# Transformer layer with causal attention and gated feed-forward in parallel

A Trainium2 kernel in raw Bass, and a series of changes to it. Each change is traced through the code, then its result is given.

Tiles of 128 rows are normalised on the vector engine and transposed through PE, and then 64 attention units, each a head pair with one long and one short query block, run in three score batches apiece. The gate and up products of the feed-forward are spread between those batches by `gate_up_plan`, with results leaving through a ring of three PSUM banks and the hidden blocks stored to `h_sc`. Softmax weights go ACT to `pr`, by DMA transpose to `pt`, and back to PE three units later. GpSimd converts three chunks of `wdres` during attention; after it, the rest of `wdres` and `wpj_b` are filled from late buffers by ACT and GpSimd, and PE accumulates down and output projections in `ps_dn` across all eight banks. Every order between engines is an explicit semaphore count.

## The inputs

The reference program's inputs, by name, type and shape:

~~~text
L0_attn_x: float32 [8, 2048, 1024]
L0_attn_W_attn: float32 [1024, 3072]
L0_attn_b_attn: float32 [3072]
L0_attn_W_proj: float32 [1024, 1024]
L0_attn_b_proj: float32 [1024]
L0_attn_temperature: float32 [1]
L0_ffn_w_gate: int32 [3072, 1024]
L0_ffn_w_up: int32 [3072, 1024]
L0_ffn_w_down: int32 [1024, 3072]
~~~

## The kernel

This version passes the check below. Parts that the changes do not touch are left out, as marked.

~~~python
import contextlib
import math
import numpy as np
import ml_dtypes
import concourse.bass as bass
import concourse.mybir as mybir
from concourse.bass_utils import run_bass_kernel_spmd
from concourse.alu_op_type import AluOpType
F32 = mybir.dt.float32
BF16 = mybir.dt.bfloat16
I32 = mybir.dt.int32
AF = mybir.ActivationFunctionType
AX = mybir.AxisListType
BF = ml_dtypes.bfloat16
C = 1024
H = 16
HID = 3072
DC = C // 128
HCN = HID // 128
HCP = HCN // 2
NHP = H // 2
VW = 65
VS = 16 * 2 * VW
NU = 8 * NHP
LAG = 3
NF_ATT = 92
SEMS = (
    "l_id", "l_const", "l_x0", "l_x1", "l_x2", "l_x3", "l_wv0", "l_wv1", "l_wv2", "l_wv3", "l_wq", "l_st",
    "l_bp", "l_lw0", "l_lw1", "l_lw2", "s_h0", "s_h1", "s_h2", "s_h3",
    "l_ta0", "l_ta1", "l_ta2", "l_tb0", "l_tb1", "l_tb2", "l_yt0", "l_yt1",
    "l_hb0", "l_hb1", "l_hc", "l_xr0", "l_xr1", "s_out0", "s_out1",
    "g_set", "g_th", "g_s", "g_gu", "g_wq", "g_wd", "g_lw", "g_xr",
    "v_t", "v_cbq", "v_ln", "v_xn", "v_mx", "v_rc", "v_y", "v_h", "v_out",
    "a_sd", "a_xe", "a_cv", "a_cq", "a_v", "a_k", "a_e", "a_th", "a_g", "a_yb", "a_lw", "a_t",
    "p_xT", "p_v", "p_qk", "p_s", "p_av", "p_g", "p_u", "p_d", "p_dl",
)
NT = 16
NTB = 4
NF = NTB * HCN
def unit_of(n):
    p, x = divmod(n, 8)
    return p, x, x if p % 2 == 0 else 7 - x
def y_block(p, tt):
    j = tt if tt < 8 else 15 - tt
    x = j if p % 2 == 0 else 7 - j
    return 2 * x + (1 if tt < 8 else 0)
def batch_of(k):
    n, b = divmod(k, 3)
    j = unit_of(n)[2]
    if b == 0:
        return n, 15 - j, 0, 1024
    if b == 1:
        return n, 15 - j, 1024, (8 - j) * 128
    return n, j, 0, (j + 1) * 128
NSB = 3 * NU
NST = 3 * (NU + LAG)
def rows_at(k):
    n, b = divmod(k, 3)
    n -= LAG
    if n < 0 or n >= NU:
        return []
    return [[(n, 0)], [(n, 1), (n, 2), (n, 3)], []][b]
def qk_at(k):
    n, b = divmod(k, 3)
    p, x, _ = unit_of(n)
    return (p + 1, x) if b == 0 and n < NU - 8 else None
def gate_up_plan():
    room = []
    for k in range(NST):
        if k < NSB:
            t = 2 * (295 + 1.06 * batch_of(k)[3])
        else:
            t = 3000.0
        for n, r in rows_at(k):
            j = unit_of(n)[2]
            t -= 30 * ((16 - j) if r < 2 else (j + 1))
        if qk_at(k) is not None:
            t -= 8 * 216
        room.append(t)
    total = NF_ATT * 16 * 216
    lo, hi = -10000.0, 10000.0
    for _ in range(60):
        mid = (lo + hi) / 2
        if sum(max(0.0, x + mid) for x in room) < total:
            lo = mid
        else:
# ... lines 87 to 93 left out
FM = gate_up_plan()
GU = [("g", 0)]
for _f in range(1, NF):
    GU += [("g", _f), ("u", _f - 1)]
GU.append(("u", NF - 1))
def gu_of(f):
    if f < NF - 8:
        return f // 4, f % 4
    f -= NF - 8
    return HCN - 2 + f % 4 // 2, f // 4 * 2 + f % 2
def v_at(i):
    if i == 1:
        return [(0, 0), (1, 0)]
    at = [(i - 1, 0)] if 3 <= i <= NT else []
    if 11 <= i <= NT:
        at += [(2 * (i - 11), 1), (2 * (i - 11) + 1, 1)]
    if i == NT + 1:
        at += [(tt, 1) for tt in range(12, NT)]
    return at
def qk0_at(i):
    return i // 4 - 1 if i % 4 == 1 and 5 <= i else None
# ... lines 115 to 128 left out
MADE = products()
PLACE = {what: s for s, what in enumerate(MADE)}
V_ORDER = {what: n for n, what in enumerate(w for w in MADE if w[0] == "v")}
def ended(k, what):
    m0 = FM[k - 1] if k else 0
    return [GU[m // 8][1] for m in range(m0, FM[k]) if m % 8 == 7 and GU[m // 8][0] == what]
def ended_late(what):
    return [GU[m // 8][1] for m in range(NF_ATT * 16, NF * 16) if m % 8 == 7 and GU[m // 8][0] == what]
def extra_loads():
    out = {}
    for p in range(2, NHP):
        f = FM[24 * (p - 2)] // 16 + 1 if p > 2 else 6
        f = f + (2 - f) % 4
        out[f] = ("q", p)
    f = FM[24 * 7] // 16 + 1
    f = f + (2 - f) % 4
    for c in range(3):
        out[f + 4 * c] = ("d", c)
    return out
EXTRA = extra_loads()
def staged_loads():
    out = [("g", 0), ("g", 1), ("q", 1), ("g", 2)]
    for f in range(NF):
        if f % 4 == 0 and f // 4 >= 1:
            if f + 2 in EXTRA:
                out.append(EXTRA[f + 2])
            elif f // 4 + 2 < HCN:
                out.append(("g", f // 4 + 2))
        if f in EXTRA and f // 4 + 2 < HCN:
            out.append(("g", f // 4 + 2))
    return out
STAGED = staged_loads()
def staged_to(what):
    return sum(32 if kind == "g" else 16 for kind, _ in STAGED[:STAGED.index(what) + 1])
NEARLY = sum(1 for what in EXTRA.values() if what[0] == "d")
NLATE = HCP - NEARLY + 4
LATE_ON = ["a", "a", "a"] + ["ga"[t % 2] for t in range(NLATE - 3)]
def late_done(t):
    return f"{LATE_ON[t]}_lw", LATE_ON[:t + 1].count(LATE_ON[t])
def build_program(T):
    nc = bass.Bass("TRN2", target_bir_lowering=False)
    def din(name, shape, dt):
        return nc.dram_tensor(name, shape, dt, kind="ExternalInput").ap()
    xin = din("xin", [T, C], F32)
    wqk_r = din("wqk_r", [NHP, 128, 2048], F32)
    wv_r = din("wv_r", [8, 128, 1024], F32)
    battn_qk = din("battn_qk", [128, 16], F32)
# ... lines 176 to 184 left out
    out_d = nc.dram_tensor("out", [T, C], F32, kind="ExternalOutput").ap()
    h_sc = nc.dram_tensor("h_sc", [NTB, 128, HCN * 512], BF16, kind="Internal").ap()
    st = contextlib.ExitStack()
    with st:
        E = st.enter_context
        sem = {s: E(nc.semaphore(s)) for s in SEMS}
        def sb(stack, name, shape, dt):
            return stack.enter_context(nc.sbuf_tensor(name, shape, dt))
# ... lines 193 to 219 left out
        VY = sb(st, "VY", [128, (NHP + 1) * VS], BF16)
# ... lines 221 to 255 left out
        with contextlib.ExitStack() as s4:
            ps_s = s4.enter_context(nc.psum_tensor("ps_s", [128, 2048], F32))
            ps_y = s4.enter_context(nc.psum_tensor("ps_y", [128, 512], F32))
            ps_r = s4.enter_context(nc.psum_tensor("ps_r", [128, 1536], F32))
        with contextlib.ExitStack() as s5:
            ps_dn = s5.enter_context(nc.psum_tensor("ps_dn", [128, 4096], F32))
# ... lines 262 to 265 left out
        VY5 = VY.rearrange("p (s t j d) -> p s t j d", s=NHP + 1, t=NT, j=2)
        def ring(*what):
            b = PLACE[what] % 3
            return ps_r[:, b * 512:(b + 1) * 512]
        def row(n, r):
            p, _, j = unit_of(n)
            long, short = 16 - j, j + 1
            return ((15 - j, 2 * p, 0, long), (15 - j, 2 * p + 1, 17, long),
                    (j, 2 * p, long, short), (j, 2 * p + 1, 17 + long, short))[r]
        def scores(n, r, c0, w):
            long = 16 - unit_of(n)[2]
            o = r % 2 * 17 * 128 + (long * 128 if r >= 2 else 0) + c0
            return sc[:, o:o + w]
        @block.sync
        def _(e):
            def load_x(i):
                if i >= 4:
                    e.wait_ge(sem["v_xn"], i - 3)
                e.dma_start(out=xstage[i % 4][:, :], in_=xin[i * 128:(i + 1) * 128, :]).then_inc(
                    sem[f"l_x{i % 4}"], 16)
            def load_wv(c):
                if c >= 4:
                    e.wait_ge(sem["a_cv"], c - 3)
                e.dma_start(out=wv_f[c % 4][:, :], in_=wv_r[c, :, :]).then_inc(sem[f"l_wv{c % 4}"], 16)
            def turn(n, g):
                e.dma_start_transpose(
                    out=pt[n % 3][:, g * 17 * 128:(g + 1) * 17 * 128].rearrange("p (k q) -> p k q", q=128),
                    in_=pr[n % 3][:, g * 17 * 128:(g + 1) * 17 * 128]).then_inc(
                        sem[f"l_t{'ab'[g]}{n % 3}"], 16)
            def store_h(f):
                hc, tb = gu_of(f)
                e.wait_ge(sem["v_h"], f + 1)
                e.dma_start(out=h_sc[tb, :, hc * 512:(hc + 1) * 512], in_=hst[f % 4][:, :]).then_inc(
                    sem[f"s_h{tb}"], 16)
            def load_staged(o):
                kind, c = STAGED[o]
                if o:
                    last, m = STAGED[o - 1]
                    if last == "g":
                        e.wait_ge(sem["g_gu"], 2 * (m + 1))
                    elif last == "q":
                        e.wait_ge(sem["g_wq"], m)
                    else:
                        e.wait_ge(sem["g_wd"], m + 1)
                if kind == "g":
                    e.dma_start(out=stage_i[:, 0:1024], in_=wg_r[c, :, :]).then_inc(sem["l_st"], 16)
                    e.dma_start(out=stage_i[:, 1024:2048], in_=wu_r[c, :, :]).then_inc(sem["l_st"], 16)
                elif kind == "q":
                    e.dma_start(out=stage_f[:, :], in_=wqk_r[c, :, :]).then_inc(sem["l_st"], 16)
                else:
                    e.dma_start(out=stage_i[:, :], in_=wd_r[c, :, :]).then_inc(sem["l_st"], 16)
            def load_late(t):
                if t >= 3:
                    name, count = late_done(t - 3)
                    e.wait_ge(sem[name], count)
                if t < HCP - NEARLY:
                    e.dma_start(out=late_i[t % 3][:, :], in_=wd_r[t + NEARLY, :, :]).then_inc(
                        sem[f"l_lw{t % 3}"], 16)
                else:
                    e.dma_start(out=late_f[t % 3][:, :], in_=wproj_r[t - HCP + NEARLY, :, :]).then_inc(
                        sem[f"l_lw{t % 3}"], 16)
            for i in range(2):
                load_x(i)
            for c in range(2):
                load_wv(c)
            load_x(2)
# ... lines 332 to 345 left out
            def store_and_load(f):
                store_h(f)
                h, x = divmod(f, 4)
                if x == 0 and f + 2 in EXTRA:
                    load_staged(STAGED.index(EXTRA[f + 2]))
                if (x == 0 and h and f + 2 not in EXTRA or f in EXTRA) and h + 2 < HCN:
                    load_staged(STAGED.index(("g", h + 2)))
            for k in range(NST):
                if k < NSB and k % 3 == 2:
                    n = k // 3
                    if n >= 3:
                        e.wait_ge(sem["p_av"], n - 2)
                    for g in range(2):
                        e.wait_ge(sem["a_e"], 4 * n + g + 3)
                        turn(n, g)
                for f in ended(k, "u"):
                    store_and_load(f)
                n = k // 3 - LAG
                if k % 3 == 1 and n >= 0 and n % 8 == 7:
                    p = n // 8
                    e.wait_ge(sem["v_y"], n + 1)
                    e.dma_start_transpose(out=VY[:, p * VS:p * VS + T].rearrange("p (k q) -> p k q", q=128),
                                          in_=ysb[p % 2][:, :]).then_inc(sem[f"l_yt{p % 2}"], 16)
                if k == NSB + 1:
                    e.wait_ge(sem["v_mx"], 2 * NSB)
                    e.wait_ge(sem["a_e"], 4 * NU)
                    for n in range(NU - 3, NU):
                        for x in "ab":
                            e.wait_ge(sem[f"l_t{x}{n % 3}"], 16 * (n // 3 + 1))
                    e.wait_ge(sem["s_h0"], 16 * sum(1 for i in range(k + 1) for f in ended(i, "u") if gu_of(f)[1] == 0))
                    e.dma_start(out=hb0[:, 0:(HCN - 3) * 512], in_=h_sc[0, :, 0:(HCN - 3) * 512]).then_inc(
                        sem["l_hc"], 16)
                if k >= NSB and k % 3 == 2:
                    e.wait_ge(sem["p_av"], k // 3 - LAG + 1)
                    load_late(k // 3 - NU)
            t = 3
            for f in ended_late("u"):
                store_h(f)
                if f == NF - 5:
                    e.wait_ge(sem["s_h0"], 16 * HCN)
                    e.dma_start(out=hb0[:, (HCN - 3) * 512:], in_=h_sc[0, :, (HCN - 3) * 512:]).then_inc(
                        sem["l_hb0"], 16)
                if f >= NF - 3:
                    load_late(t)
                    t += 1
            e.wait_ge(sem["s_h2"], 16 * HCN)
            e.wait_ge(sem["s_h3"], 16 * HCN)
            while t < NLATE:
                load_late(t)
                if t == HCP - NEARLY:
                    e.dma_start(out=bias_b[:, :], in_=bproj[:, :].broadcast_to([128, C])).then_inc(
                        sem["l_bp"], 16)
                t += 1
            e.wait_ge(sem["p_u"], NF)
            e.wait_ge(sem["s_h1"], 16 * HCN)
            e.dma_start(out=hb1[:, :], in_=h_sc[1, :, :]).then_inc(sem["l_hb1"], 16)
            for tb in range(2, NTB):
                e.wait_ge(sem[f"s_h{tb}"], 16 * HCN)
                e.wait_ge(sem["p_d"], 4 * (tb - 1))
                e.dma_start(out=hb[tb % 2][:, :], in_=h_sc[tb, :, :]).then_inc(sem[f"l_hb{tb % 2}"], 16)
        @block.gpsimd
        def _(e):
            def convert_gu(h):
                e.wait_ge(sem["l_st"], staged_to(("g", h)))
                if h >= 2:
                    e.wait_ge(sem["p_u"], 4 * (h - 1))
                e.tensor_copy(wgbuf[h % 2][:, :], stage_i[:, 0:1024]).then_inc(sem["g_gu"], 1)
                e.tensor_copy(wubuf[h % 2][:, :], stage_i[:, 1024:2048]).then_inc(sem["g_gu"], 1)
            def convert_wq(p):
                e.wait_ge(sem["l_st"], staged_to(("q", p)))
                if p >= 2:
                    e.wait_ge(sem["p_qk"], 8 * (p - 1))
                e.tensor_copy(wqk_b[p % 2][:, :], stage_f[:, :]).then_inc(sem["g_wq"], 1)
            def convert_wd(c):
                e.wait_ge(sem["l_st"], staged_to(("d", c)))
                e.wait_ge(sem["p_qk"], 8 * NHP)
                if c >= 2:
                    e.wait_ge(sem["p_s"], 2 * (NSB - 24))
                e.tensor_copy(wdres[:, c * 2048:(c + 1) * 2048], stage_i[:, :]).then_inc(sem["g_wd"], 1)
            def convert_late(t):
                e.wait_ge(sem[f"l_lw{t % 3}"], 16 * (t // 3 + 1))
                if t < HCP - NEARLY:
                    c = t + NEARLY
                    e.tensor_copy(wdres[:, c * 2048:(c + 1) * 2048], late_i[t % 3][:, :]).then_inc(
                        sem["g_lw"], 1)
                else:
                    c = t - HCP + NEARLY
                    e.tensor_copy(wpj_b[:, c * 2048:(c + 1) * 2048], late_f[t % 3][:, :]).then_inc(
                        sem["g_lw"], 1)
            def silu(f):
                e.wait_ge(sem["a_th"], f + 1)
                e.tensor_scalar(th_s[f % 2][:, :], th_s[f % 2][:, :], 1.0, 1.0, AluOpType.add,
                                AluOpType.mult).then_inc(sem["g_th"], 1)
                e.wait_ge(sem["g_th"], f + 1)
                e.wait_ge(sem["a_g"], f + 1)
                if f >= 2:
                    e.wait_ge(sem["v_h"], f - 1)
                e.tensor_tensor(gs_s[f % 2][:, :], th_s[f % 2][:, :], gh_s[f % 2][:, :],
                                AluOpType.mult).then_inc(sem["g_s"], 1)
            e.memset(VY.rearrange("p (s g d) -> p s g d", s=NHP + 1, d=VW)[:, 1:, :, 64:65], 1.0).then_inc(
                sem["g_set"], 1)
            e.iota(ramp[:, :], [[1, T]], base=-T, channel_multiplier=0,
                   allow_small_or_imprecise_dtypes=True).then_inc(sem["g_set"], 1)
            e.wait_ge(sem["g_set"], 2)
            e.affine_select(ramp[:, T - 128:T], ramp[:, T - 128:T], [[-1, 128]], AluOpType.is_ge, -1e38, base=0,
                            channel_multiplier=1).then_inc(sem["g_set"], 1)
            e.wait_ge(sem["v_xn"], NT - 3)
            e.wait_ge(sem["a_cq"], 1)
            convert_gu(0)
            convert_gu(1)
            convert_wq(1)
            def gate_and_loads(f):
                silu(f)
                h, x = divmod(f, 4)
                if x == 0 and 2 <= h + 1 < HCN:
                    convert_gu(h + 1)
                if f in EXTRA:
                    kind, c = EXTRA[f]
                    if kind == "q":
                        convert_wq(c)
                    else:
                        convert_wd(c)
            for k in range(NST):
                for f in ended(k, "g"):
                    gate_and_loads(f)
            for f in ended_late("g"):
                gate_and_loads(f)
            e.wait_ge(sem["v_h"], NF)
            for t in range(NLATE):
                if LATE_ON[t] == "g":
                    convert_late(t)
            e.wait_ge(sem["g_gu"], 2 * HCN)
            e.wait_ge(sem["l_bp"], 16)
            for tt in range(NT):
# ... lines 480 to 483 left out
                if tt >= 1:
                    e.wait_ge(sem[f"l_xr{(tt - 1) % 2}"], 16 * ((tt - 1) // 2 + 1))
                    e.tensor_tensor(xres[(tt - 1) % 2][:, :], xres[(tt - 1) % 2][:, :], bias_b[:, :],
                                    AluOpType.add).then_inc(sem["g_xr"], 1)
            e.wait_ge(sem["l_xr1"], 16 * (NT // 2))
            e.tensor_tensor(xres[1][:, :], xres[1][:, :], bias_b[:, :], AluOpType.add).then_inc(sem["g_xr"], 1)
        @block.vector
        def _(e):
            e.memset(eps_s[:, :], 1e-5).then_inc(sem["v_t"], 1)
            def stats(i):
                b = i % 4
                e.wait_ge(sem[f"l_x{b}"], 16 * (i // 4 + 1))
                for k in range(2):
                    e.bn_stats(st6[b][:, 6 * k:6 * k + 6], xstage[b][:, k * 512:(k + 1) * 512]).then_inc(
                        sem["v_ln"], 1)
                e.wait_ge(sem["v_ln"], 4 * i + 2 - (1 if i > 4 else 0))
                e.bn_aggr(mv[b][:, :], st6[b][:, :]).then_inc(sem["v_ln"], 1)
            def normed(i):
                b = i % 4
                e.wait_ge(sem["a_sd"], i + 1)
                e.reciprocal(rs[b][:, :], sd[b][:, :]).then_inc(sem["v_ln"], 1)
                e.wait_ge(sem["v_ln"], 4 * i + 4 + (3 if 4 <= i < NT - 1 else 0))
                if i >= 4:
                    e.wait_ge(sem["p_xT"], i - 3)
                e.tensor_scalar(xn_st[b][:, :], xstage[b][:, :], mv[b][:, 0:1], rs[b][:, :],
                                AluOpType.subtract, AluOpType.mult).then_inc(sem["v_xn"], 1)
            for i in range(4):
                stats(i)
                normed(i)
            for i in range(4, NT + 1):
                if i < NT:
                    stats(i)
                if i > 4:
                    normed(i - 1)
                if i == 5:
                    e.wait_ge(sem["l_const"], 16 * 4)
                    e.tensor_scalar(t8_s[:, :], temp_s[:, :], 8.0, None, AluOpType.mult).then_inc(sem["v_t"], 1)
                    e.wait_ge(sem["v_t"], 2)
                    e.reciprocal(cvec_s[:, :], t8_s[:, :]).then_inc(sem["v_t"], 1)
                    e.wait_ge(sem["v_t"], 3)
                    e.tensor_scalar(cv8_s[:, :], invs_s[:, :], cvec_s[:, :], None, AluOpType.mult).then_inc(
                        sem["v_cbq"], 1)
                    e.wait_ge(sem["v_cbq"], 1)
                    e.tensor_tensor(cbq_s[:, :], bqk_s[:, 0:NHP], cv8_s[:, :], AluOpType.mult).then_inc(
                        sem["v_cbq"], 1)
                    e.tensor_scalar(bv127_s[:, :], bv_s[:, :], 127.0, None, AluOpType.mult).then_inc(
                        sem["v_cbq"], 1)
            def biased(k):
                n, i, c0, w = batch_of(k)
                p, _, j = unit_of(n)
                b = k % 3
                wide = (i + 1) * 128
                for g in range(2):
                    e.wait_ge(sem["p_s"], 2 * k + g + 1)
                    if k == 0:
                        e.wait_ge(sem["g_set"], 3)
                        e.wait_ge(sem["p_v"], 2 * NT)
                    if n and b < 2:
                        e.wait_ge(sem["a_e"], 4 * (n - 1) + 2 * b + g + 1)
                    at = n % 2 * 6 + 2 * b + g
                    start = 3.0e38
                    if b == 1:
                        e.wait_ge(sem["v_mx"], 2 * (k - 1) + g + 1)
                        start = cm[:, at - 2:at - 1]
                    e.tensor_tensor_reduce(scores(n, g + (2 if b == 2 else 0), c0, w),
                                           ps_s[:, g * 1024:g * 1024 + w],
                                           ramp[:, T - wide + c0:T - wide + c0 + w], -slope[2 * p + g], start,
                                           AluOpType.add, AluOpType.min, cm[:, at:at + 1]).then_inc(
                                               sem["v_mx"], 1)
            def normalised(n):
                p, x, _ = unit_of(n)
                par = n % 2
                y3 = ps_y[:, 0:4 * VW].rearrange("p (i d) -> p i d", d=VW)
                e.wait_ge(sem["p_av"], n + 1)
                e.reciprocal(rc[:, par * 4:par * 4 + 4].unsqueeze(2), y3[:, :, 64:65]).then_inc(sem["v_rc"], 1)
                e.wait_ge(sem["v_rc"], n + 1)
                if p >= 2 and x == 0:
                    e.wait_ge(sem[f"l_yt{p % 2}"], 16 * (p // 2))
                e.scalar_tensor_tensor(
                    ysb[p % 2][:, x * 256:(x + 1) * 256].rearrange("p (i d) -> p i d", d=64),
                    y3[:, :, 0:64], 127.0,
                    rc[:, par * 4:par * 4 + 4].unsqueeze(2).broadcast_to([128, 4, 64]),
                    AluOpType.mult, AluOpType.mult).then_inc(sem["v_y"], 1)
            def gate_times_up(f):
                e.wait_ge(sem["g_s"], f + 1)
                e.wait_ge(sem["p_u"], f + 1)
                if f >= NF - 4:
                    e.wait_ge(sem[f"s_h{gu_of(f - 4)[1]}"], 16 * HCN)
                elif f >= 4:
                    e.wait_ge(sem[f"s_h{f % 4}"], 16 * (f // 4))
                e.scalar_tensor_tensor(hst[f % 4][:, :], ring("u", f), 1.0 / 127.0, gs_s[f % 2][:, :],
                                       AluOpType.mult, AluOpType.mult).then_inc(sem["v_h"], 1)
            for k in range(NST):
                if k < NSB:
# ... lines 578 to 584 left out
            for tt in range(NT):
                e.wait_ge(sem["g_xr"], tt + 1)
                if tt >= 2:
                    e.wait_ge(sem[f"s_out{tt % 2}"], 16 * (tt // 2))
                for half in range(2):
# ... lines 590 to 594 left out
                    e.scalar_tensor_tensor(outsb[tt % 2][:, half * 512:(half + 1) * 512],
                                           ps_dn[:, bk * 512:(bk + 1) * 512], 1.0 / 127.0,
                                           xres[tt % 2][:, half * 512:(half + 1) * 512],
                                           AluOpType.mult, AluOpType.add).then_inc(sem["v_out"], 1)
        @block.scalar
        def _(e):
            def evac_qk(p, u):
                tc = u // 2
                e.wait_ge(sem["p_qk"], 8 * p + u + 1)
                if p == 0 and u == 0:
                    e.wait_ge(sem["v_cbq"], 3)
                if u % 2:
                    e.activation(kst[p % 2][:, tc * 512:(tc + 1) * 512], ring("q", p, u), AF.Identity,
                                 bias=bqk_s[:, 8 + p:9 + p]).then_inc(sem["a_k"], 1)
                else:
                    e.activation(qst[p % 2][:, tc * 512:(tc + 1) * 512], ring("q", p, u), AF.Identity,
                                 bias=cbq_s[:, p:p + 1], scale=cv8_s[:, p:p + 1]).then_inc(sem["a_k"], 1)
            def tanh_gate(f):
                e.wait_ge(sem["p_g"], f + 1)
                if f >= 2:
                    e.wait_ge(sem["g_s"], f - 1)
                e.activation(th_s[f % 2][:, :], ring("g", f), AF.Tanh, scale=0.5 / 127.0).then_inc(
                    sem["a_th"], 1)
                e.activation(gh_s[f % 2][:, :], ring("g", f), AF.Copy, scale=0.5 / 127.0).then_inc(
                    sem["a_g"], 1)
            def convert_wv(c):
                e.wait_ge(sem[f"l_wv{c % 4}"], 16 * (c // 4 + 1))
                e.activation(wv_b[:, c * 1024:(c + 1) * 1024], wv_f[c % 4][:, :], AF.Copy).then_inc(
                    sem["a_cv"], 1)
            def convert_late(t):
                e.wait_ge(sem[f"l_lw{t % 3}"], 16 * (t // 3 + 1))
                if t < HCP - NEARLY:
                    c = t + NEARLY
                    e.activation(wdres[:, c * 2048:(c + 1) * 2048], late_i[t % 3][:, :], AF.Copy).then_inc(
                        sem["a_lw"], 1)
                else:
                    c = t - HCP + NEARLY
                    e.activation(wpj_b[:, c * 2048:(c + 1) * 2048], late_f[t % 3][:, :], AF.Copy).then_inc(
                        sem["a_lw"], 1)
            def deviation(i):
                b = i % 4
                e.wait_ge(sem["v_ln"], 4 * i + 3 - (1 if i > 4 else 0))
                e.activation(sd[b][:, :], mv[b][:, 1:2], AF.Sqrt, bias=eps_s[:, :]).then_inc(sem["a_sd"], 1)
            def turned_x(i):
                e.wait_ge(sem["p_xT"], i + 1)
                e.activation(xT3[:, :, i * 128:(i + 1) * 128],
                             ps_s[:, i % 2 * 1024:i % 2 * 1024 + 1024].rearrange("p (d t) -> p d t", d=DC),
                             AF.Copy).then_inc(sem["a_xe"], 1)
            e.dma_start(out=ident_s[:, :], in_=ident[:, :]).then_inc(sem["l_id"], 16)
            for dst, src in ((temp_s[:, :], temp[:, :].broadcast_to([128, 1])),
                             (bqk_s[:, :], battn_qk[:, :]), (invs_s[:, :], invs[:, :]),
                             (bv_s[:, :], battn_v[:, :])):
                e.dma_start(out=dst, in_=src).then_inc(sem["l_const"], 16)
            e.wait_ge(sem["v_t"], 1)
            e.activation(junk_s[:, 0:1], eps_s[:, :], AF.Sqrt).then_inc(sem["a_t"], 1)
            deviation(0)
# ... lines 651 to 658 left out
            for i in range(3, NT + 4):
                if i < NT:
                    deviation(i)
                for tt, half in v_at(i - 2):
                    e.wait_ge(sem["p_v"], V_ORDER["v", tt, half] + 1)
                    if tt == 0 and half == 0:
                        e.wait_ge(sem["g_set"], 1)
                    e.activation(VY5[:, 1 + half * 4:5 + half * 4, tt, :, 0:64],
                                 ring("v", tt, half).rearrange("p (s j d) -> p s j d", j=2, d=64),
# ... lines 668 to 680 left out
            def weights(n, r):
                _, _, b0, blocks = row(n, r)
                at = n % 2 * 6 + 2 + r
                e.wait_ge(sem["v_mx"], 6 * n + r + 3)
                if r == 0 and n >= 3:
                    for x in "ab":
                        e.wait_ge(sem[f"l_t{x}{n % 3}"], 16 * (n // 3))
                e.activation(pr[n % 3][:, b0 * 128:(b0 + blocks) * 128], scores(n, r, 0, blocks * 128), AF.Exp,
                             bias=cm[:, at:at + 1], scale=-1.0).then_inc(sem["a_e"], 1)
            def value_bias(p):
                e.wait_ge(sem[f"l_yt{p % 2}"], 16 * (p // 2 + 1))
                e.activation(VY[:, p * VS:p * VS + T], VY[:, p * VS:p * VS + T], AF.Identity,
                             bias=bv127_s[:, p:p + 1]).then_inc(sem["a_yb"], 1)
            for k in range(NST):
                if k < NSB and qk_at(k) is not None:
                    evac_qk(*qk_at(k))
                for f in ended(k, "g"):
                    tanh_gate(f)
                if k < NSB and k % 3:
                    for r in range(2):
                        weights(k // 3, r + (0 if k % 3 == 1 else 2))
                n = k // 3 - LAG - 4
                if k < NSB and k % 3 == 0 and n >= 0 and n % 8 == 7:
                    value_bias(n // 8)
            for f in ended_late("g"):
                tanh_gate(f)
                if f >= NF - 3:
                    convert_late(f - NF + 3)
            value_bias(NHP - 1)
            e.wait_ge(sem["v_h"], NF)
            for t in range(3, NLATE):
                if LATE_ON[t] == "a":
                    convert_late(t)
            for tt in range(NT):
                if tt < NT - 1:
                    e.wait_ge(sem["v_out"], 2 * tt + 2)
                    e.dma_start(out=out_d[tt * 128:(tt + 1) * 128, :], in_=outsb[tt % 2][:, :]).then_inc(
                        sem[f"s_out{tt % 2}"], 16)
                    continue
# ... lines 720 to 727 left out
        def _(e):
            def bank_free(*what):
                s = PLACE[what]
                if s < 3:
# ... lines 732 to 739 left out
                if kind == "u":
                    e.wait_ge(sem["v_h"], of[0] + 1)
            def q_or_k(p, u):
                f0 = (u % 2) * 128
                tc = u // 2
                bank_free("q", p, u)
                ps = ring("q", p, u)
                for dc in range(DC):
                    mm = e.matmul(ps, wqk_b[p % 2][:, f0 + dc * 256:f0 + dc * 256 + 128],
                                  xnT[:, dc * T + tc * 512:dc * T + (tc + 1) * 512],
                                  start=(dc == 0), stop=(dc == DC - 1))
                mm.then_inc(sem["p_qk"], 1)
            def gate_up(m0, m1):
                for m in range(m0, m1):
# ... lines 754 to 756 left out
                    if dc == 0:
                        bank_free(what, f)
                        if what == "g":
                            e.wait_ge(sem["g_gu"], 2 * hc + 2)
                    w = wubuf[hc % 2] if what == "u" else wgbuf[hc % 2]
                    mm = e.matmul(ring(what, f), w[:, dc * 128:(dc + 1) * 128],
                                  xnT[:, dc * T + tb * 512:dc * T + tb * 512 + 512],
                                  start=(dc == 0), stop=(dc == DC - 1))
                    if dc == DC - 1:
                        mm.then_inc(sem["p_" + what], 1)
            def turn_x(i):
                e.wait_ge(sem["v_xn"], i + 1)
                if i >= 2:
                    e.wait_ge(sem["a_xe"], i - 1)
                for dc in range(DC):
                    mm = e.matmul(ps_s[:, i % 2 * 1024 + dc * 128:i % 2 * 1024 + dc * 128 + 128],
                                  xn_st[i % 4][:, dc * 128:(dc + 1) * 128], ident_s[:, :],
                                  start=(dc % 4 == 0), stop=(dc % 4 == 3))
                mm.then_inc(sem["p_xT"], 1)
            def value(tt, half):
                e.wait_ge(sem["a_xe"], tt + 1)
                bank_free("v", tt, half)
                ps = ring("v", tt, half)
                for dc in range(DC):
                    if tt == 0 and dc % 2 == 0:
                        e.wait_ge(sem["a_cv"], half * 4 + dc // 2 + 1)
                    mm = e.matmul(ps, xnT[:, dc * T + tt * 128:dc * T + (tt + 1) * 128],
                                  wv_b[:, half * 4096 + dc * 512:half * 4096 + dc * 512 + 512],
                                  start=(dc == 0), stop=(dc == DC - 1))
                mm.then_inc(sem["p_v"], 1)
# ... lines 787 to 799 left out
            def score_batch(k):
# ... lines 801 to 806 left out
                for o in range(0, w, 512):
                    wo = min(512, w - o)
                    for g in range(2):
# ... lines 810 to 812 left out
                        if o + wo == w:
                            mm.then_inc(sem["p_s"], 1)
            def weighted(n, r):
                i, h, b0, blocks = row(n, r)
                if r < 2:
                    e.wait_ge(sem[f"l_t{'ab'[r]}{n % 3}"], 16 * (n // 3 + 1))
                if r == 0 and n:
                    e.wait_ge(sem["v_y"], n)
                if r == 0 and n == 0:
                    e.wait_ge(sem["a_v"], 2 * NT)
# ... lines 823 to 826 left out
                if r == 3:
                    mm.then_inc(sem["p_av"], 1)
            for k in range(NST):
                m0 = FM[k - 1] if k else 0
                mid = m0 + (FM[k] - m0 + 1) // 2
                if k < NSB:
                    score_batch(k)
                    if qk_at(k) is not None:
                        p, u = qk_at(k)
                        if u == 0:
                            e.wait_ge(sem["g_wq"], p)
                        q_or_k(p, u)
                gate_up(m0, mid)
# ... lines 840 to 842 left out
            gate_up(NF_ATT * 16, NF * 16)
            def down(tt, hc, half):
                tb, ts = divmod(tt, 4)
                r0 = tt % 4 * 1024 + half * 512
                return e.matmul(ps_dn[:, r0:r0 + 512], hb[tb % 2][:, hc * 512 + ts * 128:hc * 512 + ts * 128 + 128],
                                wdres[:, hc * 1024 + half * 512:hc * 1024 + half * 512 + 512],
                                start=(hc == 0), stop=False)
            def project(tt, p, half):
                r0 = tt % 4 * 1024 + half * 512
                b = y_block(p, tt)
                return e.matmul(ps_dn[:, r0:r0 + 512], VY[:, p * VS + b * 128:p * VS + b * 128 + 128],
                                wpj_b[:, p * C + half * 512:p * C + half * 512 + 512],
                                start=False, stop=(p == NHP - 1))
            e.wait_ge(sem["v_mx"], 2 * NSB)
            e.wait_ge(sem["l_hc"], 16)
            for hc in range(HCN):
                if hc % 2 == 0:
                    c = hc // 2
                    if c < NEARLY:
                        e.wait_ge(sem["g_wd"], c + 1)
                    else:
                        name, count = late_done(c - NEARLY)
                        e.wait_ge(sem[name], count)
                if hc == HCN - 3:
                    e.wait_ge(sem["l_hb0"], 16)
                for tt in range(4):
                    for half in range(2):
                        if hc == 0 and tt == 2:
                            if half == 0:
                                e.wait_ge(sem["v_y"], NU)
                            else:
                                e.wait_ge(sem["v_h"], NF)
                        down(tt, hc, half)
            for tt in range(NT):
                tb, ts = divmod(tt, 4)
                if tt == 0:
                    e.wait_ge(sem["a_yb"], NHP)
                    e.wait_ge(sem["g_lw"], LATE_ON.count("g"))
                    e.wait_ge(sem["a_lw"], LATE_ON.count("a"))
                if tt >= 4:
                    e.wait_ge(sem["v_out"], 2 * (tt - 3))
                    if ts == 0:
                        e.wait_ge(sem[f"l_hb{tb % 2}"], 16 * (tb // 2 + 1))
                if tt == NT - 1:
                    for half in range(2):
                        for hc in range(HCN):
                            down(tt, hc, half)
                        for p in range(NHP):
                            mm = project(tt, p, half)
                        mm.then_inc(sem["p_d" if half else "p_dl"], 1)
# ... lines 893 to 903 left out
def _slopes():
    start = 2.0 ** (-(2.0 ** -(math.log2(H) - 3)))
    return [float(np.float32(start * start ** i)) for i in range(H)]
def _consts():
    inv = np.repeat(1.0 / np.array(_slopes(), dtype=np.float64).reshape(NHP, 2), 64, axis=1)
    return {
        "ident": np.eye(128, dtype=BF),
        "invs": np.ascontiguousarray(inv.T.astype(np.float32)),
    }
# ... lines 913 to 937 left out
def kernel(L0_attn_x, L0_attn_W_attn, L0_attn_b_attn, L0_attn_W_proj,
           L0_attn_b_proj, L0_attn_temperature, L0_ffn_w_gate, L0_ffn_w_up,
           L0_ffn_w_down):
    T = int(L0_attn_x.shape[1])
# ... lines 942 to 956 left out
~~~

## The check

Each version is built for the chip and then run in the instruction-level simulator with its race detector on. The run must end, and the outputs must be finite and agree with the reference within bounds. A version can fail by a data race (a PSUM bank conflict among them), a semaphore race, a deadlock, NaN or inf, wrong values, a read of memory that it has not written, or a refusal by the build. The simulator fills memory that was never written with NaN and refuses most reads of bytes that still belong to an earlier tile.

## Change 1, to the kernel above

~~~diff
--- before.py
+++ after.py
@@ -23,7 +23,7 @@
 VS = 16 * 2 * VW
 NU = 8 * NHP
 LAG = 3
-NF_ATT = 92
+NF_ATT = 88
 SEMS = (
     "l_id", "l_const", "l_x0", "l_x1", "l_x2", "l_x3", "l_wv0", "l_wv1", "l_wv2", "l_wv3", "l_wq", "l_st",
     "l_bp", "l_lw0", "l_lw1", "l_lw2", "s_h0", "s_h1", "s_h2", "s_h3",
@@ -70,7 +70,7 @@
         if k < NSB:
             t = 2 * (295 + 1.06 * batch_of(k)[3])
         else:
-            t = 3000.0
+            t = 1500.0
         for n, r in rows_at(k):
             j = unit_of(n)[2]
             t -= 30 * ((16 - j) if r < 2 else (j + 1))
~~~

The change lowers NF_ATT from 92 to 88 and halves the time that `gate_up_plan` credits to steps after the last score batch. Two things are to be checked: whether the `s_h0` count awaited at `k == NSB + 1` covers every block that the first `hb0` load reads, and whether the shifted `EXTRA` positions let each `convert_wq` and `convert_wd` run before its consumer waits.

At step 193 sync first issues the stores of `ended(k, "u")`, then waits for 16 times the number of `s_h0` stores issued so far, so the count means that all of them landed. The load reads blocks 0 to 20, the last stored at f = 80, whose up product ends at matmul 1303. The rooms sum to about 259,970 ns against `total` = 88 · 16 · 216 = 304,128, so `mid` is near 220. Steps 194 to 200 then hold 7 · 1500 - 2 · 1020 + 7 · 220 ns, about 46 matmuls, and FM[193] is near 1362. All 21 blocks are covered.

For `("q", p)` with p > 2, gate f ends at matmul 16f - 1, at most 63 past FM[24(p - 2)]; 24 steps hold about 159. `convert_wq(p)` thus precedes PE's `g_wq` wait at step 24(p - 1), and its `p_qk` products were issued before step 24(p - 2). FM[168] near 1140 places `("d", c)` at gates 74, 78 and 82, after the last product (step 165) and batch 167. Gate 82 ends at 1311, and PE awaits `g_wd` only in the down phase.

Verdict: it passes the check.

Result: the version passed the check.

## Change 2, on top of change 1

~~~diff
--- before.py
+++ after.py
@@ -140,10 +140,6 @@
         f = FM[24 * (p - 2)] // 16 + 1 if p > 2 else 6
         f = f + (2 - f) % 4
         out[f] = ("q", p)
-    f = FM[24 * 7] // 16 + 1
-    f = f + (2 - f) % 4
-    for c in range(3):
-        out[f + 4 * c] = ("d", c)
     return out
 EXTRA = extra_loads()
 def staged_loads():
@@ -160,8 +156,7 @@
 STAGED = staged_loads()
 def staged_to(what):
     return sum(32 if kind == "g" else 16 for kind, _ in STAGED[:STAGED.index(what) + 1])
-NEARLY = sum(1 for what in EXTRA.values() if what[0] == "d")
-NLATE = HCP - NEARLY + 4
+NLATE = HCP + 4
 LATE_ON = ["a", "a", "a"] + ["ga"[t % 2] for t in range(NLATE - 3)]
 def late_done(t):
     return f"{LATE_ON[t]}_lw", LATE_ON[:t + 1].count(LATE_ON[t])
@@ -303,26 +298,22 @@
                     last, m = STAGED[o - 1]
                     if last == "g":
                         e.wait_ge(sem["g_gu"], 2 * (m + 1))
-                    elif last == "q":
+                    else:
                         e.wait_ge(sem["g_wq"], m)
-                    else:
-                        e.wait_ge(sem["g_wd"], m + 1)
                 if kind == "g":
                     e.dma_start(out=stage_i[:, 0:1024], in_=wg_r[c, :, :]).then_inc(sem["l_st"], 16)
                     e.dma_start(out=stage_i[:, 1024:2048], in_=wu_r[c, :, :]).then_inc(sem["l_st"], 16)
-                elif kind == "q":
+                else:
                     e.dma_start(out=stage_f[:, :], in_=wqk_r[c, :, :]).then_inc(sem["l_st"], 16)
-                else:
-                    e.dma_start(out=stage_i[:, :], in_=wd_r[c, :, :]).then_inc(sem["l_st"], 16)
             def load_late(t):
                 if t >= 3:
                     name, count = late_done(t - 3)
                     e.wait_ge(sem[name], count)
-                if t < HCP - NEARLY:
-                    e.dma_start(out=late_i[t % 3][:, :], in_=wd_r[t + NEARLY, :, :]).then_inc(
+                if t < HCP:
+                    e.dma_start(out=late_i[t % 3][:, :], in_=wd_r[t, :, :]).then_inc(
                         sem[f"l_lw{t % 3}"], 16)
                 else:
-                    e.dma_start(out=late_f[t % 3][:, :], in_=wproj_r[t - HCP + NEARLY, :, :]).then_inc(
+                    e.dma_start(out=late_f[t % 3][:, :], in_=wproj_r[t - HCP, :, :]).then_inc(
                         sem[f"l_lw{t % 3}"], 16)
             for i in range(2):
                 load_x(i)
@@ -392,7 +383,7 @@
             e.wait_ge(sem["s_h3"], 16 * HCN)
             while t < NLATE:
                 load_late(t)
-                if t == HCP - NEARLY:
+                if t == HCP:
                     e.dma_start(out=bias_b[:, :], in_=bproj[:, :].broadcast_to([128, C])).then_inc(
                         sem["l_bp"], 16)
                 t += 1
@@ -416,20 +407,14 @@
                 if p >= 2:
                     e.wait_ge(sem["p_qk"], 8 * (p - 1))
                 e.tensor_copy(wqk_b[p % 2][:, :], stage_f[:, :]).then_inc(sem["g_wq"], 1)
-            def convert_wd(c):
-                e.wait_ge(sem["l_st"], staged_to(("d", c)))
-                e.wait_ge(sem["p_qk"], 8 * NHP)
-                if c >= 2:
-                    e.wait_ge(sem["p_s"], 2 * (NSB - 24))
-                e.tensor_copy(wdres[:, c * 2048:(c + 1) * 2048], stage_i[:, :]).then_inc(sem["g_wd"], 1)
             def convert_late(t):
                 e.wait_ge(sem[f"l_lw{t % 3}"], 16 * (t // 3 + 1))
-                if t < HCP - NEARLY:
-                    c = t + NEARLY
+                if t < HCP:
+                    c = t
                     e.tensor_copy(wdres[:, c * 2048:(c + 1) * 2048], late_i[t % 3][:, :]).then_inc(
                         sem["g_lw"], 1)
                 else:
-                    c = t - HCP + NEARLY
+                    c = t - HCP
                     e.tensor_copy(wpj_b[:, c * 2048:(c + 1) * 2048], late_f[t % 3][:, :]).then_inc(
                         sem["g_lw"], 1)
             def silu(f):
@@ -460,11 +445,7 @@
                 if x == 0 and 2 <= h + 1 < HCN:
                     convert_gu(h + 1)
                 if f in EXTRA:
-                    kind, c = EXTRA[f]
-                    if kind == "q":
-                        convert_wq(c)
-                    else:
-                        convert_wd(c)
+                    convert_wq(EXTRA[f][1])
             for k in range(NST):
                 for f in ended(k, "g"):
                     gate_and_loads(f)
@@ -623,12 +604,12 @@
                     sem["a_cv"], 1)
             def convert_late(t):
                 e.wait_ge(sem[f"l_lw{t % 3}"], 16 * (t // 3 + 1))
-                if t < HCP - NEARLY:
-                    c = t + NEARLY
+                if t < HCP:
+                    c = t
                     e.activation(wdres[:, c * 2048:(c + 1) * 2048], late_i[t % 3][:, :], AF.Copy).then_inc(
                         sem["a_lw"], 1)
                 else:
-                    c = t - HCP + NEARLY
+                    c = t - HCP
                     e.activation(wpj_b[:, c * 2048:(c + 1) * 2048], late_f[t % 3][:, :], AF.Copy).then_inc(
                         sem["a_lw"], 1)
             def deviation(i):
@@ -858,11 +839,8 @@
             for hc in range(HCN):
                 if hc % 2 == 0:
                     c = hc // 2
-                    if c < NEARLY:
-                        e.wait_ge(sem["g_wd"], c + 1)
-                    else:
-                        name, count = late_done(c - NEARLY)
-                        e.wait_ge(sem[name], count)
+                    name, count = late_done(c)
+                    e.wait_ge(sem[name], count)
                 if hc == HCN - 3:
                     e.wait_ge(sem["l_hb0"], 16)
                 for tt in range(4):
~~~

The change drops the early staging of three `wd_r` chunks, so that all HCP chunks reach `wdres` through `load_late` and `convert_late`. Two things are to be checked: whether chunks 0 to 2 of `wdres` are written only after earlier users of those bytes finish, without the `p_qk` and `p_s` waits, and whether `late_done(c)` names the semaphore and count that prove chunk c converted.

Chunks 0 to 2 are now written by ACT's `convert_late(0)` to `convert_late(2)`, each behind its `l_lw` wait. Sync issues those loads at steps 194, 197 and 200, after its wait at step 193 for `v_mx` 2 * NSB = 384. DVE reaches 384 only after `p_s` 384, the end of the last score batch. PE matmuls complete in program order (the Trainium skill, "TensorE: Matmul & The Clock Gate"), and the last q/k product was issued at step 165. Both removed conditions, `p_qk` 64 and `p_s` 336, are therefore already implied.

`LATE_ON` has 16 entries: "a" for 0, 1, 2, 4, 6, ..., 14 and "g" for 3, 5, ..., 15. ACT converts 0, 1, 2 in the late-gate loop and then its even slots in order; GpSimd takes its odd slots in order. Since `c = t`, `late_done(c)` gives `a_lw` 1 to 3, `g_lw` 1, `a_lw` 4, up to `g_lw` 5 for chunk 11, each the increment of that very conversion. The totals, nine and seven, equal PE's last two counts.

Verdict: it passes the check.

Result: the version passed the check.

## Change 3, to the kernel above

~~~diff
--- before.py
+++ after.py
@@ -860,25 +860,21 @@
                     c = hc // 2
                     if c < NEARLY:
                         e.wait_ge(sem["g_wd"], c + 1)
+                    elif (c - NEARLY) % 2 == 0:
+                        e.wait_ge(sem["g_lw"], (c - NEARLY) // 2 + 1)
                     else:
-                        name, count = late_done(c - NEARLY)
-                        e.wait_ge(sem[name], count)
-                if hc == HCN - 3:
+                        e.wait_ge(sem["a_lw"], (c - NEARLY) // 2 + 1)
+                if hc == HCN - 2:
                     e.wait_ge(sem["l_hb0"], 16)
                 for tt in range(4):
                     for half in range(2):
-                        if hc == 0 and tt == 2:
-                            if half == 0:
-                                e.wait_ge(sem["v_y"], NU)
-                            else:
-                                e.wait_ge(sem["v_h"], NF)
                         down(tt, hc, half)
             for tt in range(NT):
                 tb, ts = divmod(tt, 4)
                 if tt == 0:
                     e.wait_ge(sem["a_yb"], NHP)
-                    e.wait_ge(sem["g_lw"], LATE_ON.count("g"))
-                    e.wait_ge(sem["a_lw"], LATE_ON.count("a"))
+                    e.wait_ge(sem["g_lw"], (NLATE + 1) // 2)
+                    e.wait_ge(sem["a_lw"], NLATE // 2)
                 if tt >= 4:
                     e.wait_ge(sem["v_out"], 2 * (tt - 3))
                     if ts == 0:
~~~

The change replaces the `late_done` waits on the tensor engine with alternating `g_lw` and `a_lw` counts, delays the `l_hb0` wait by one block, and removes the `v_y` and `v_h` waits. Two things are to be checked: whether the new counts agree with the conversions `LATE_ON` assigns, and whether `ps_dn` is written only after the last reads of `ps_y` and `ps_r`.

`LATE_ON` marks eight slots "a" and five, 3, 5, 7, 9 and 11, "g". Slot 0, chunk 3, is converted on ACT but now awaited as `g_lw` 1, and the wait at `tt == 0` asks for `g_lw` 7, which five conversions never reach. Block hc = 21 also runs before `l_hb0`, though the first `hb0` load holds blocks 0 to 20. All of these lie at hc = 6 or later; hc = 0 consults only `g_wd`.

`ps_s` takes four banks, `ps_y` bank 4 and `ps_r` banks 5 to 7, and the 4096 columns of `ps_dn` cover all eight. At hc = 0, `down(2, 0, 1)` starts at column 2560, bank 5. The removed `v_h` NF stood before that write: `v_h` 96 follows `g_s` 96, which follows `a_g` 96, ACT's read of gate 95. The waits left, `v_mx`, `l_hc` and `g_wd`, do not follow that read. The ring serves 32 + 64 + 192 = 288 products, the last three being gate 95, up 94 and up 95, so gate 95 has place 285 and lies in bank 5. PE can write bank 5 while ACT still reads `ps_r` there, and PSUM does not arbitrate (the Trainium skill, "PSUM — Partial Sum Buffer"). This conflict is met before those.

Verdict: it fails with a data race.

Result: the version failed with a data race.

~~~text
PsumBankConflict: PSUM bank conflict (core 0): PE WRITE(ps_dn) and the earlier Activation READ(ps_r) both use PSUM bank 5, partitions 0-31, and nothing orders them: the earlier instruction is Activation instruction #601 and engine PE is only synchronized with Activation instructions through #598. Two engines may not access one 2048-byte PSUM bank within the same 32-partition quadrant at the same time, reads included and whether or not their bytes overlap (here partitions 0-127 on Activation and 0-127 on PE): the bank is one single-ported RAM per partition and the hardware does not arbitrate. On trn2 the NEFF runs to completion and NRT reports TRAINIUM_NC_ERROR_TYPE_PSUM_COLLISION (NRT_EXEC_COMPLETED_WITH_ERR, code 1004), a colliding read can return corrupted data and a colliding Activation or DVE write is mostly dropped; measured for every pairing of a PE write, an Activation read or write and a DVE read or write in one block, clean across quadrants and across banks. Order the two with a semaphore wait, or put them on different banks. (neuron-cc's scheduler fences such pairs, in a pass concourse does not run; Tile serializes the accesses to each PSUM bank.)
[cut]
~~~
